# A change to a kernel

A Trainium2 kernel in raw Bass for eight cores. Each change is traced through the code before it is run; then its result is given, and at the end why.

## The inputs

From the reference program:

~~~python
kernel_name = 'mk_prb_d1_jaxref_1024_ee5abd'
def setup_inputs(seed: int = 0):
    np.random.seed(seed)
    _w = jnp.asarray
    def _L0_attn_setup():
        import jax, jax.numpy as jnp
        import numpy as np
        E = 1024
        H = 16
        D = E // H
        K = 17
        SCALE = D ** (-0.5)
        MAX_DIST = float(K // 2)
        MASK_PENALTY = 10000.0
        def _ln(x, g, b, eps=1e-05):
            mu = jnp.mean(x, axis=-1, keepdims=True)
            var = jnp.mean(jnp.square(x - mu), axis=-1, keepdims=True)
            return (x - mu) * jax.lax.rsqrt(var + eps) * g + b
        key = jax.random.key(seed)
        ks = jax.random.split(key, 6)
        def s(k, shape, std):
            return jax.random.normal(k, shape, jnp.float32) * std
        return {'x': jax.random.normal(ks[0], (4, 2048, E), jnp.float32), 'Wq': s(ks[1], (E, E), E ** (-0.5)), 'Wkv': s(ks[2], (E, 2 * E), E ** (-0.5)), 'q_g': jnp.ones((D,), jnp.float32), 'q_b': jnp.zeros((D,), jnp.float32), 'k_g': jnp.ones((D,), jnp.float32), 'k_b': jnp.zeros((D,), jnp.float32), 'Wwin': s(ks[3], (E, 2 * H), 0.1 * E ** (-0.5)), 'bwin': jnp.zeros((2 * H,), jnp.float32), 'Wout': s(ks[4], (E, E), E ** (-0.5))}
    _L0_attn_in = _L0_attn_setup()
    def _L0_ffn_setup():
        import jax, jax.numpy as jnp
        import numpy as np
        MANT_BITS = 8
        _PWL_X = jnp.linspace(-4.0, 4.0, 33, dtype=jnp.float32)
        _PWL_Y = 0.5 * _PWL_X * (1.0 + jax.lax.erf(_PWL_X / jnp.sqrt(jnp.float32(2.0))))
        def float2fix(x, mantissa_bits):
            s = jnp.float32(2.0 ** mantissa_bits)
            q = jnp.round(x * s) / s
            return x + jax.lax.stop_gradient(q - x)
        def pwlin_gelu_basic(x, mantissa_bits_in, mantissa_bits_out):
            xq = float2fix(x, mantissa_bits_in)
            y = jnp.interp(xq, _PWL_X, _PWL_Y)
            y = jnp.where(xq > 4.0, xq, jnp.where(xq < -4.0, jnp.float32(0.0), y))
            return float2fix(y, mantissa_bits_out)
        key = jax.random.key(seed)
        k_x, k_w1, k_b1, k_w2, k_b2 = jax.random.split(key, 5)
        dim, ff_dim = (1024, 4096)
        B, S = (32, 512)
        sc1 = 1.0 / np.sqrt(dim)
        sc2 = 1.0 / np.sqrt(ff_dim)
        return {'x': jax.random.normal(k_x, (B, S, dim), dtype=jnp.float32), 'w1': jax.random.uniform(k_w1, (dim, ff_dim), jnp.float32, -sc1, sc1), 'b1': jax.random.uniform(k_b1, (ff_dim,), jnp.float32, -sc1, sc1), 'w2': jax.random.uniform(k_w2, (ff_dim, dim), jnp.float32, -sc2, sc2), 'b2': jax.random.uniform(k_b2, (dim,), jnp.float32, -sc2, sc2)}
    _L0_ffn_in = _L0_ffn_setup()
    _d = {
        "L0_attn_x": _L0_attn_in["x"],
        "L0_attn_Wq": _L0_attn_in["Wq"],
        "L0_attn_Wkv": _L0_attn_in["Wkv"],
        "L0_attn_q_g": _L0_attn_in["q_g"],
        "L0_attn_q_b": _L0_attn_in["q_b"],
        "L0_attn_k_g": _L0_attn_in["k_g"],
        "L0_attn_k_b": _L0_attn_in["k_b"],
        "L0_attn_Wwin": _L0_attn_in["Wwin"],
        "L0_attn_bwin": _L0_attn_in["bwin"],
        "L0_attn_Wout": _L0_attn_in["Wout"],
        "L0_ffn_w1": _L0_ffn_in["w1"],
        "L0_ffn_b1": _L0_ffn_in["b1"],
        "L0_ffn_w2": _L0_ffn_in["w2"],
        "L0_ffn_b2": _L0_ffn_in["b2"],
    }
    _x0 = _d["L0_attn_x"]
    _d["L0_attn_x"] = jax.random.normal(jax.random.fold_in(jax.random.key(seed), 1), (4, 4096, 1024), dtype=_x0.dtype)
    del _x0
    return _d
~~~

## The kernel

This version passes the check below. Parts that the changes do not touch are left out, as marked.

~~~python
import numpy as np
import ml_dtypes
from contextlib import ExitStack
import concourse.bass as bass
import concourse.mybir as mybir
from concourse.bass_utils import run_bass_kernel_spmd
F32 = mybir.dt.float32
BF16 = mybir.dt.bfloat16
I32 = mybir.dt.int32
I16 = mybir.dt.int16
AF = mybir.ActivationFunctionType
ALU = mybir.AluOpType
AX = mybir.AxisListType
B, L, E = 4, 4096, 1024
H, D = 16, 64
F = 4096
T = 2048
NT = 16
EC = 8
FC = 32
SEC = 512
WK = 48
# ... lines 23 to 27 left out
        self.sem, self.n = sem, 0
    def step(self, ins):
        ins.then_inc(self.sem, 1)
        self.n += 1
    def join(self, eng):
        eng.wait_ge(self.sem, self.n)
def build_nc():
# ... lines 35 to 54 left out
    v_s = nc.dram_tensor("v_s", [T + 16, E], BF16, kind="Internal").ap()
# ... lines 56 to 60 left out
    with ctx:
        def psalloc(name, shape, dt):
            return ctx.enter_context(nc.psum_tensor(name, shape, dt))
        def sem(name):
            return ctx.enter_context(nc.semaphore(name))
        def at(name, off, shape, dt):
            return nc.alloc_sbuf_tensor_at(name, shape, dt, offset=SB0 + off)
        XN, OT, QT, W1A, W1B, WORK, CONST = 0, 32768, 65536, 98304, 131072, 164096, 210176
        xnT = at("xnT", XN, [128, EC * T], BF16)
# ... lines 70 to 72 left out
        wq = at("wq", OT, [128, EC * E], BF16)
        wk = at("wk", OT + 16384, [128, EC * E], BF16)
        wv = at("wv", W1A, [128, EC * E], BF16)
        width = at("width", CONST, [128, NT * H], F32)
        nshp = at("nshp", CONST + 1024, [128, NT * H], F32)
        cI = at("cI", CONST + 2048, [128, 128], BF16)
        cR = at("cR", CONST + 2304, [128, WK], BF16)
# ... lines 80 to 82 left out
        PA = psalloc("PA", [128, 2048], F32)
        PT = psalloc("PT", [128, 2048], BF16)
        PB = psalloc("PB", [128, 1024], F32)
# ... lines 86 to 89 left out
        s_w = [sem("s_wq"), sem("s_wk"), sem("s_wv")]
# ... lines 91 to 94 left out
        g_raw = sem("g_raw")
        a_raw = sem("a_raw")
# ... lines 97 to 102 stand in the diff
        p_mm = sem("p_mm")
# ... lines 104 to 113 stand in the diff
        w_th = sem("w_th")
        c_vld = [sem("c_vld%d" % i) for i in range(3)]
        c_pad = sem("c_pad")
        c_arg = sem("c_arg")
        c_tanh = sem("c_tanh")
        c_sc = sem("c_sc")
        c_lg = sem("c_lg")
# ... lines 121 to 126 left out
        c_o = sem("c_o")
# ... lines 128 to 153 left out
        vraw, graw, araw = Raw(v_raw), Raw(g_raw), Raw(a_raw)
        NCONST = 8
        LO = W1A + 16384
        xr = [at("xr%d" % i, LO + 4096 * i, [128, E], F32) for i in range(3)]
        xn = [at("xn%d" % i, LO + 12288 + 2048 * i, [128, E], BF16) for i in range(2)]
# ... lines 159 to 165 stand in the diff
        bmean = [at("bmean%d" % i, SM + 512 + 128 * i, [128, 32], F32) for i in range(2)]
        bm2 = [at("bm2%d" % i, SM + 768 + 128 * i, [128, 32], F32) for i in range(2)]
        bvar = [at("bvar%d" % i, SM + 1024 + 128 * i, [128, 32], F32) for i in range(2)]
        bsd = [at("bsd%d" % i, SM + 1280 + 128 * i, [128, 32], F32) for i in range(2)]
        brs = [at("brs%d" % i, SM + 1536 + 128 * i, [128, 32], F32) for i in range(2)]
# ... lines 171 to 177 stand in the diff
        mskt = at("mskt", SM + 3200, [128, 16], F32)
        cep = at("cep", SM + 3264, [128, 1], F32)
        qgs = at("qgs", SM + 3296, [128, 1], F32)
        qbs = at("qbs", SM + 3328, [128, 1], F32)
# ... lines 182 to 222 stand in the diff
        def tslot(e):
            return PT[:, (e % 2) * 1024:(e % 2 + 1) * 1024]
        def heads(t, np_):
            return t[0:np_, :].rearrange("p (h d) -> p h d", d=D)
        with nc.Block(no_gpsimd_drain=True) as blk:
            @blk.sync
            def _(sync):
                def x_load(t):
                    if t >= 3:
                        sync.wait_ge(x_n, t - 2)
                    if t < NT:
# ... lines 234 to 255 stand in the diff
                             in_=Wq.rearrange("(kc p) j -> p kc j", p=128)).then_inc(s_w[0], 16)
                gp.dma_start(out=wk[:].rearrange("p (kc j) -> p kc j", j=E),
                             in_=Wkv.rearrange("(kc p) j -> p kc j", p=128)[:, :, 0:E]).then_inc(s_w[1], 16)
                gp.dma_start(out=wv[:].rearrange("p (kc j) -> p kc j", j=E),
                             in_=Wkv.rearrange("(kc p) j -> p kc j", p=128)[:, :, E:2 * E]).then_inc(s_w[2], 16)
                gp.dma_start(out=wwinb[:].rearrange("p (kc j) -> p kc j", j=2 * H),
                             in_=Wwin.rearrange("(kc p) j -> p kc j", p=128)).then_inc(s_wwin, 16)
                gp.memset(cg0[:], -48.0)
                gp.memset(cg1[:], -47.75)
# ... lines 265 to 274 stand in the diff
                        gp.dma_start(out=w2b[(b - 1) * 256:b * 256, :], in_=w2[(b - 1) * 256:b * 256, :]
                                     ).then_inc(s_w2b, 16)
            @blk.vector
            def _(v):
                def x_stats(t):
# ... lines 280 to 315 stand in the diff
                    v.scalar_tensor_tensor(bvar[b % 2][0:np_, 0:w], bssq[b % 2][0:np_, 0:w], 1.0 / D, m2,
                                           ALU.mult, ALU.subtract).then_inc(p_var, 1)
                def scale(b):
                    np_, w = (128, 32) if b < 16 else (16, 16)
                    v.wait_ge(p_sd, b + 1)
                    vraw.step(v.reciprocal(brs[b % 2][0:np_, 0:w], bsd[b % 2][0:np_, 0:w]))
                    vraw.join(v)
                    for k, u in enumerate(pair_units(b)):
# ... lines 324 to 367 stand in the diff
                v.tensor_tensor(kT[:].rearrange("p (kc t) -> p kc t", t=T + 16)[:, :, T + 8:T + 16],
                                htmp[:].rearrange("p (kc r) -> p kc r", r=16)[:, :, 8:16],
                                mskt[:, 8:16].unsqueeze(1).broadcast_to([128, EC, 8]), ALU.mult)
            @blk.scalar
            def _(a):
                def x_dev(t):
# ... lines 374 to 382 stand in the diff
                    if t < NT:
                        a.activation(xnT[:].rearrange("p (kc t) -> p kc t", t=T)[:, :, t * 128:(t + 1) * 128],
                                     tslot(e).rearrange("p (kc t) -> p kc t", t=128), AF.Copy).then_inc(t_cp, 1)
# ... lines 386 to 392 stand in the diff
                        a.activation(htmp[:], tslot(e)[:, 0:128], AF.Identity, bias=kbs[:], scale=kgs[:]
                                     ).then_inc(t_cp, 1)
                    elif p == 0:
                        a.activation(qT[:, t * E:(t + 1) * E], tslot(e), AF.Identity, bias=qbs[:], scale=qgs[:]
                                     ).then_inc(t_cp, 1)
                    else:
                        a.activation(kT[:].rearrange("p (kc t) -> p kc t", t=T + 16)[:, :, 8 + t * 128:136 + t * 128],
                                     tslot(e).rearrange("p (kc t) -> p kc t", t=128), AF.Identity, bias=kbs[:],
                                     scale=kgs[:]).then_inc(t_cp, 1)
                a.dma_start(out=cI[:], in_=ident).then_inc(s_id, 16)
                for dst, src in ((cR, Rmc), (qgs, qg2), (qbs, qb2), (kgs, kg2), (kbs, kb2),
                                 (b1s, b1c), (mskt, mskin), (bwb, bwin1)):
                    a.dma_start(out=dst[:], in_=src).then_inc(s_const, 16)
# ... lines 406 to 455 stand in the diff
                    if e >= 2:
                        pe.wait_ge(t_cp, e - 1)
                    for kc in range(EC):
                        if np_ == 128:
                            ins = pe.transpose(tslot(e)[:, kc * 128:(kc + 1) * 128], src[:, kc * 128:(kc + 1) * 128], cI[:])
                        else:
                            ins = pe.transpose(tslot(e)[:, kc * 16:(kc + 1) * 16],
                                               src[0:16, kc * 128:(kc + 1) * 128], cI[0:16, 0:16])
                    ins.then_inc(t_tr, 1)
                def x_transposes(t):
                    pe.wait_ge(x_n, t + 1)
                    transposes(ev_x[t], xn[t % 2], rows_of(t))
# ... lines 468 to 485 stand in the diff
                                ins = pe.matmul(slot(i)[0:m, s * 512:(s + 1) * 512], lhs,
# ... lines 487 to 550 stand in the diff
                                     in_=Wout.rearrange("(kc p) j -> p kc j", p=128)[:, :, 0:512]
# ... lines 552 to 557 stand in the diff
                    if n < NT:
                        v.wait_ge(c_sc, n + 1)
# ... lines 560 to 567 stand in the diff
                        vraw.step(v.reduce_sum(sme[m % 2][:], hj(lg[m % 3]), AX.X))
                    if n < NT:
                        v.wait_ge(c_lg, n + 1)
# ... lines 571 to 574 left out
                    if n < NT:
                        vraw.join(v)
                        v.tensor_tensor(hj(lg[n % 3]), hj(lg[n % 3]), over_j(nmx[n % 2][:]), ALU.add).then_inc(c_sh, 1)
                    if m >= 0:
# ... lines 579 to 581 left out
                        v.tensor_tensor(
                            pn[m % 2][:].rearrange("p (c a j) -> p a c j", a=2, j=64)[:, :, :, 0:WK],
# ... lines 584 to 595 stand in the diff
                        a.activation(lg[n % 3][:], lg[n % 3][:], AF.Exp).then_inc(c_exp, 1)
                    n = it - 2
                    if 0 <= n < NT:
# ... lines 599 to 601 left out
                        a.activation(pt[n % 2][:], ptr(n), AF.Copy).then_inc(c_pt, 1)
                    n = it - 3
# ... lines 604 to 628 stand in the diff
                        if n >= 2:
                            pe.wait_ge(c_pt, n - 1)
                        for c in range(8):
                            ins = pe.transpose(ptr(n)[:, c * 128:(c + 1) * 128], pn[n % 2][:, c * 128:(c + 1) * 128],
                                               cI[:])
                        ins.then_inc(c_ptr, 1)
                    n = it - 3
                    if 0 <= n < NT:
                        pe.wait_ge(c_pt, n + 1)
                        pe.wait_ge(c_vld[n % 3], 32 * (n // 3 + 1))
                        if n >= 1:
                            pe.wait_ge(c_o, n)
                        for ci in range(8):
                            for sub in range(4):
                                for par in range(2):
# ... lines 644 to 646 left out
                                    ins = pe.matmul(PB[p0:p0 + 64, q0:q0 + 32], vw[n % 3][p0:p0 + WK, v0:v0 + 64],
# ... lines 648 to 678 left out
        def ps1(g):
            return PB[:, (g % 2) * 512:(g % 2 + 1) * 512]
# ... lines 681 to 684 left out
        with nc.Block() as blk:
            @blk.sync
            def _(sync):
                def x_load(u):
                    if u >= 2:
                        sync.wait_ge(f_rst[u % 2], 16 * (u // 2))
                    sync.dma_start(out=xe[u % 2][:], in_=xm[rows(u % 16), (u // 16) * 512:(u // 16 + 1) * 512]
                                   ).then_inc(f_xld[u % 2], 16)
# ... lines 693 to 760 left out
            def _(pe):
                for s in range(NSEC + 1):
                    for i in range(FC):
                        if s < NSEC:
                            g = FC * s + i
                            if s == 0 and i % 4 == 0:
                                pe.wait_ge(f_w1ld[i // 4], 16)
# ... lines 768 to 774 stand in the diff
                            if i % 16 == 0:
                                pe.wait_ge(s_wo[i // 16], 16)
                            if i >= 2:
                                pe.wait_ge(f_silu, i - 1)
                            wo, tt = (woA, woB)[i // 16], i % 16
                            for kc in range(EC):
                                ins = pe.matmul(pso(i), oT[:, kc * T + tt * 128:kc * T + (tt + 1) * 128],
                                                wo[:, kc * 512:(kc + 1) * 512], start=(kc == 0), stop=(kc == EC - 1))
                            ins.then_inc(f_womm, 1)
# ... lines 784 to 793 left out
                        def step(r, fc, cc):
                            return pe.matmul(ps2(r), hid[(s - 1) % 2][:, (31 - fc) * 512 + r * 128:(31 - fc) * 512 + (r + 1) * 128],
                                             w2_of(cc)[:, (fc % 2) * 512:(fc % 2 + 1) * 512],
                                             start=(fc == 0), stop=(fc == FC - 1))
# ... lines 798 to 878 left out
            def _(a):
                a.wait_ge(f_b1, 1)
                for st in range(NG + 3):
# ... lines 882 to 899 left out
                    if g < NG:
# ... lines 901 to 904 left out
                        a.activation(ghi[g % 3][:], ix[g % 3][:], AF.Gelu, bias=cg1[:], scale=1.0 / 256.0).then_inc(f_act, 1)
                    if 1 <= st <= 32:
# ... lines 907 to 910 left out
                        a.activation(att[u % 4][:], pso(u), AF.Tanh).then_inc(f_silu_t, 1)
# ... lines 912 to 915 left out
            @blk.gpsimd
# ... lines 917 to 923 stand in the diff
                    if 2 <= st < 34:
                        u = st - 2
                        gp.wait_ge(f_silu, u + 1)
                        gp.wait_ge(f_xld[u % 2], 16 * (u // 2 + 1))
                        gp.tensor_tensor(xe[u % 2][:], att[u % 4][:], xe[u % 2][:], ALU.add).then_inc(f_r, 1)
                    gp.wait_ge(f_act, g + 1)
                    gp.tensor_tensor(ghi[g % 3][:], ghi[g % 3][:], glo[g % 3][:], ALU.subtract).then_inc(f_dg, 1)
    return nc
def kernel(L0_attn_x, L0_attn_Wq, L0_attn_Wkv, L0_attn_q_g, L0_attn_q_b,
           L0_attn_k_g, L0_attn_k_b, L0_attn_Wwin, L0_attn_bwin, L0_attn_Wout,
# ... lines 934 to 940 stand in the diff
    w2v = np.ascontiguousarray(np.asarray(L0_ffn_w2, dtype=np.float32))
    qg = np.asarray(L0_attn_q_g, np.float32)
# ... lines 943 to 985 left out
~~~

## The check

Each version is built for the chip and then run in the instruction-level simulator with its race detector on. The run must end, and the outputs must be finite and agree with the reference within bounds. A version can fail by a data race, a semaphore race, a deadlock, NaN or inf, wrong values, a read of memory that it has not written, or a refusal by the build. The simulator fills memory that was never written with NaN and refuses most reads of bytes that still belong to an earlier tile.

## Change 1, to the kernel above

~~~diff
--- before.py
+++ after.py
@@ -97,6 +97,7 @@
         x_ld = [sem("x_ld%d" % i) for i in range(3)]
         x_mv = sem("x_mv")
         x_sd = sem("x_sd")
+        x_bc = sem("x_bc")
         x_n = sem("x_n")
         t_tr = sem("t_tr")
         t_cp = sem("t_cp")
@@ -104,10 +105,15 @@
         p_silu = sem("p_silu")
         p_sq = sem("p_sq")
         p_ssq = sem("p_ssq")
+        p_mean = sem("p_mean")
         p_var = sem("p_var")
         p_sd = sem("p_sd")
         p_c = sem("p_c")
         p_n = sem("p_n")
+        v_mm = sem("v_mm")
+        v_th = sem("v_th")
+        v_out = sem("v_out")
+        v_halo = sem("v_halo")
         v_st = [sem("v_st0"), sem("v_st1")]
         w_mm = sem("w_mm")
         w_in = sem("w_in")
@@ -159,7 +165,7 @@
         sv = [at("sv%d" % i, WORK + 4096 * i, [128, E], F32) for i in range(4)]
         sq = [at("sq%d" % i, WORK + 16384 + 4096 * i, [128, E], F32) for i in range(2)]
         nb = [at("nb%d" % i, WORK + 24576 + 2048 * i, [128, E], BF16) for i in range(4)]
-        vst = [at("vst%d" % i, WORK + 32768 + 2048 * i, [128, E], BF16) for i in range(2)]
+        wtmp = at("wtmp", WORK + 32768, [128, E], F32)
         SM = WORK + 36864
         bsum = [at("bsum%d" % i, SM + 128 * i, [128, 32], F32) for i in range(2)]
         bssq = [at("bssq%d" % i, SM + 256 + 128 * i, [128, 32], F32) for i in range(2)]
@@ -171,7 +177,8 @@
         xst = [at("xst%d" % i, SM + 1792 + 64 * i, [128, 16], F32) for i in range(2)]
         xsd = [at("xsd%d" % i, SM + 1920 + 32 * i, [128, 1], F32) for i in range(2)]
         xrs = [at("xrs%d" % i, SM + 1984 + 32 * i, [128, 1], F32) for i in range(2)]
-        xnhf = at("xnhf", SM + 2048, [128, EC * 16], BF16)
+        xnb = [at("xnb%d" % i, SM + 2048 + 32 * i, [128, 1], F32) for i in range(2)]
+        xnhf = at("xnhf", WORK + 44544, [128, EC * 16], BF16)
         htmp = at("htmp", SM + 2304, [128, 128], BF16)
         wwinb = at("wwinb", SM + 2560, [128, EC * 2 * H], BF16)
         bwb = at("bwb", SM + 3072, [128, 2 * H], F32)
@@ -182,41 +189,31 @@
         kgs = at("kgs", SM + 3360, [128, 1], F32)
         kbs = at("kbs", SM + 3392, [128, 1], F32)
         cex = at("cex", SM + 3424, [128, 1], F32)
-        wtmp = sq[1]
-        NU = 50
-        def unit(i):
-            if i < 12:
-                return i // 4, i % 4
-            if i < 48:
-                return i % 3, i // 3
-            return i - 47, 16
-        def pair_end(b):
-            return 2 * b + 1 if b < 4 else (3 * b + 1 if b < 16 else 48)
-        ends = {pair_end(b): b for b in range(17)}
-        ln_of = {}
-        for i in range(NU):
-            if unit(i)[0] < 2:
-                ln_of[i] = len(ln_of)
+        units = [(0, t) for t in range(4)] + [(1, t) for t in range(4)]
+        units += [(p, t) for t in range(4, 15) for p in range(2)]
+        units += [(2, 0), (0, 15), (1, 15), (1, 16)]
+        NU = len(units)
+        UW = units.index((2, 0))
+        lns = [i for i in range(NU) if i != UW]
+        ln_of = {i: l for l, i in enumerate(lns)}
+        ends = {lns[min(2 * b + 1, 32)]: b for b in range(17)}
         def pair_units(b):
-            e = pair_end(b)
-            return [e] if b == 16 else [e - 1, e]
+            return lns[2 * b:2 * b + 2]
         def rows_of(t):
             return 128 if t < NT else 16
-        def due(i):
-            if i - 4 in ends:
-                return pair_units(ends[i - 4])[0]
-            if i - 5 in ends and ends[i - 5] < 16:
-                return pair_units(ends[i - 5])[1]
-            return None
+        due = {i: [] for i in range(NU + 6)}
+        for e, b in ends.items():
+            for k, u in enumerate(pair_units(b)):
+                due[e + 4 + k].append(u)
         ev_x = {t: t for t in range(4)}
         ev_n = {}
         n_ev = 4
-        for i in range(NU + 5):
-            if i % 3 == 1 and 4 <= (i + 2) // 3 <= 16:
-                ev_x[(i + 2) // 3] = n_ev
+        for i in range(NU + 6):
+            if i % 2 == 0 and 4 <= (i + 2) // 2 <= 16:
+                ev_x[(i + 2) // 2] = n_ev
                 n_ev += 1
-            if due(i) is not None:
-                ev_n[due(i)] = n_ev
+            for u in due[i]:
+                ev_n[u] = n_ev
                 n_ev += 1
         def slot(i):
             return (PA[:, 0:1024], PA[:, 1024:2048], PB[:, 0:1024])[i % 3]
@@ -234,22 +231,8 @@
                         sync.dma_start(out=xr[t % 3][:], in_=xm[t * 128:(t + 1) * 128, :]).then_inc(x_ld[t % 3], 16)
                     else:
                         sync.dma_start(out=xr[t % 3][0:16, :], in_=xh).then_inc(x_ld[t % 3], 16)
-                for t in range(7):
+                for t in range(17):
                     x_load(t)
-                for i in range(NU):
-                    p, t = unit(i)
-                    if i % 3 == 0 and 4 <= i // 3 + 1 <= 13:
-                        x_load(i // 3 + 4)
-                    if p == 2:
-                        vs = vst[t % 2]
-                        sync.wait_ge(p_silu, i + 1)
-                        if t < NT:
-                            sync.dma_start(out=v_s[8 + t * 128:8 + (t + 1) * 128, :], in_=vs[:]).then_inc(v_st[t % 2], 16)
-                        else:
-                            sync.dma_start(out=v_s[0:8, :], in_=vs[0:8, :]).then_inc(v_st[t % 2], 16)
-                            sync.dma_start(out=v_s[T + 8:T + 16, :], in_=vs[8:16, :]).then_inc(v_st[t % 2], 16)
-                sync.wait_ge(v_st[0], 16 * 10)
-                sync.wait_ge(v_st[1], 16 * 8)
             @blk.gpsimd
             def _(gp):
                 gp.dma_start(out=wq[:].rearrange("p (kc j) -> p kc j", j=E),
@@ -265,10 +248,11 @@
                 gp.memset(cex[:], 1e-5 / 65536.0)
                 gp.memset(cep[:], 1e-5).then_inc(s_set, 1)
                 for b in range(17):
-                    gp.wait_ge(p_var, b + 1)
+                    gp.wait_ge(p_mean, b + 1)
                     for k, u in enumerate(pair_units(b)):
-                        np_ = rows_of(unit(u)[1])
+                        np_ = rows_of(units[u][1])
                         s = heads(sv[ln_of[u] % 4], np_)
+                        gp.wait_ge(p_sq, ln_of[u] + 1)
                         m = bmean[b % 2][0:np_, 16 * k:16 * k + 16]
                         gp.tensor_tensor(s, s, m.unsqueeze(2).broadcast_to([np_, H, D]), ALU.subtract).then_inc(p_c, 1)
                     if b >= 1:
@@ -280,36 +264,41 @@
                     np_ = rows_of(t)
                     xt, st = xr[t % 3][0:np_, :], xst[t % 2][0:np_, :]
                     v.wait_ge(x_ld[t % 3], 16 * (t // 3 + 1))
+                    if t >= 2:
+                        v.wait_ge(x_bc, t - 1)
                     v.bn_stats(st[:, 0:6], xt[:, 0:512])
                     vraw.step(v.bn_stats(st[:, 6:12], xt[:, 512:1024]))
                     vraw.join(v)
                     v.bn_aggr(st[:, 12:14], st[:, 0:12]).then_inc(x_mv, 1)
-                def x_norm(t):
+                def x_scale(t):
                     np_ = rows_of(t)
                     v.wait_ge(x_sd, t + 1)
+                    if t >= 2:
+                        v.wait_ge(x_n, t - 1)
                     vraw.step(v.reciprocal(xrs[t % 2][0:np_, :], xsd[t % 2][0:np_, :]))
-                    if t >= 2:
-                        v.wait_ge(t_tr, ev_x[t - 2] + 1)
                     vraw.join(v)
-                    v.tensor_scalar(xn[t % 2][0:np_, :], xr[t % 3][0:np_, :], xst[t % 2][0:np_, 12:13],
-                                    xrs[t % 2][0:np_, :], ALU.subtract, ALU.mult).then_inc(x_n, 1)
+                    v.scalar_tensor_tensor(xnb[t % 2][0:np_, :], xst[t % 2][0:np_, 12:13], -1.0, xrs[t % 2][0:np_, :],
+                                           ALU.mult, ALU.mult).then_inc(x_bc, 1)
                 def sums(i):
                     l = ln_of[i]
                     b = l // 2
-                    np_ = rows_of(unit(i)[1])
+                    np_ = rows_of(units[i][1])
                     k = 16 * (l % 2)
-                    v.wait_ge(p_silu, i + 1)
+                    v.wait_ge(p_silu, l + 1)
                     vraw.step(v.reduce_sum(bsum[b % 2][0:np_, k:k + 16], heads(sv[l % 4], np_), AX.X))
+                    if i in ends:
+                        w = k + 16
+                        if b >= 2:
+                            v.wait_ge(p_c, 2 * b - 2)
+                        vraw.join(v)
+                        v.tensor_scalar(bmean[b % 2][0:np_, 0:w], bsum[b % 2][0:np_, 0:w], 1.0 / D, None, ALU.mult
+                                        ).then_inc(p_mean, 1)
                     v.wait_ge(p_sq, l + 1)
                     v.reduce_sum(bssq[b % 2][0:np_, k:k + 16], heads(sq[l % 2], np_), AX.X).then_inc(p_ssq, 1)
                 def variance(b):
                     np_, w = (128, 32) if b < 16 else (16, 16)
                     me, m2 = bmean[b % 2][0:np_, 0:w], bm2[b % 2][0:np_, 0:w]
-                    if b >= 2:
-                        v.wait_ge(p_c, 2 * b - 2)
-                    vraw.join(v)
-                    vraw.step(v.tensor_scalar(me, bsum[b % 2][0:np_, 0:w], 1.0 / D, None, ALU.mult))
-                    vraw.join(v)
+                    v.wait_ge(p_mean, b + 1)
                     vraw.step(v.tensor_tensor(m2, me, me, ALU.mult))
                     vraw.join(v)
                     v.wait_ge(p_ssq, min(2 * b + 2, 33))
@@ -324,44 +313,46 @@
                         l = ln_of[u]
                         v.wait_ge(p_c, l + 1)
                         if l >= 4:
-                            v.wait_ge(t_tr, ev_n[pair_units((l - 4) // 2)[l % 2]] + 1)
+                            v.wait_ge(t_tr, ev_n[lns[l - 4]] + 1)
                         r = brs[b % 2][0:np_, 16 * k:16 * k + 16].unsqueeze(2).broadcast_to([np_, H, D])
                         v.tensor_tensor(heads(nb[l % 4], np_), heads(sv[l % 4], np_), r, ALU.mult).then_inc(p_n, 1)
                 x_stats(0)
                 x_stats(1)
-                x_norm(0)
+                x_scale(0)
+                x_scale(1)
                 x_stats(2)
-                x_norm(1)
                 x_stats(3)
-                x_norm(2)
-                x_norm(3)
+                x_scale(2)
+                x_scale(3)
                 v.wait_ge(s_const, 16 * NCONST)
                 v.tensor_scalar(qgs[:], qgs[:], 0.125, None, ALU.mult)
                 v.tensor_scalar(qbs[:], qbs[:], 0.125, None, ALU.mult)
                 v.tensor_scalar(b1s[:], b1s[:], 256.0, 12288.0, ALU.mult, ALU.add).then_inc(s_set, 1)
+                th = wtmp[:, 512:1024].rearrange("p (t w c a) -> p w t c a", t=NT, w=2, a=2)
                 for i in range(NU + 2):
-                    if i % 3 == 0 and 4 <= i // 3 + 1 <= 16:
-                        x_norm(i // 3 + 1)
+                    if i % 2 == 0 and 4 <= (i + 6) // 2 <= 16:
+                        x_stats((i + 6) // 2)
                     if i - 2 in ends:
                         scale(ends[i - 2])
-                    if i % 3 == 2 and 4 <= (i + 4) // 3 <= 16:
-                        x_stats((i + 4) // 3)
+                    if i == UW + 1:
+                        v.wait_ge(p_mm, UW + 1)
+                        v.scalar_tensor_tensor(wtmp[:, 0:512].rearrange("p (t w) -> p t w", w=2 * H),
+                                               slot(UW)[:, 0:512].rearrange("p (t w) -> p t w", w=2 * H), 1.0 / 256.0,
+                                               bwb[:].unsqueeze(1).broadcast_to([128, NT, 2 * H]), ALU.mult, ALU.add
+                                               ).then_inc(w_in, 1)
                     if i in ln_of:
                         sums(i)
                     if i in ends:
                         variance(ends[i])
-                v.wait_ge(w_mm, 1)
-                v.scalar_tensor_tensor(wtmp[:, 0:512].rearrange("p (t w) -> p t w", w=2 * H),
-                                       PB[:, 0:512].rearrange("p (t w) -> p t w", w=2 * H), 1.0 / 256.0,
-                                       bwb[:].unsqueeze(1).broadcast_to([128, NT, 2 * H]), ALU.mult, ALU.add
-                                       ).then_inc(w_in, 1)
-                th = wtmp[:, 512:1024].rearrange("p (t w c a) -> p w t c a", t=NT, w=2, a=2)
-                v.wait_ge(w_th, 1)
-                v.tensor_scalar(width[:].rearrange("p (t a c) -> p t c a", t=NT, a=2), th[:, 0], 4.0, 4.5,
-                                ALU.mult, ALU.add)
-                v.tensor_scalar(nshp[:].rearrange("p (t a c) -> p t c a", t=NT, a=2), th[:, 1], -2.375, -2.625,
-                                ALU.mult, ALU.add)
-                v.wait_ge(t_cp, ev_n[48] + 1)
+                    if i % 2 == 0 and 4 <= (i + 4) // 2 <= 16:
+                        x_scale((i + 4) // 2)
+                    if i == UW + 2:
+                        v.wait_ge(w_th, 1)
+                        v.tensor_scalar(width[:].rearrange("p (t a c) -> p t c a", t=NT, a=2), th[:, 0], 4.0, 4.5,
+                                        ALU.mult, ALU.add)
+                        v.tensor_scalar(nshp[:].rearrange("p (t a c) -> p t c a", t=NT, a=2), th[:, 1], -2.375, -2.625,
+                                        ALU.mult, ALU.add)
+                v.wait_ge(t_cp, ev_n[NU - 1] + 1)
                 v.tensor_tensor(kT[:].rearrange("p (kc t) -> p kc t", t=T + 16)[:, :, 0:8],
                                 htmp[:].rearrange("p (kc r) -> p kc r", r=16)[:, :, 0:8],
                                 mskt[:, 0:8].unsqueeze(1).broadcast_to([128, EC, 8]), ALU.mult)
@@ -374,9 +365,16 @@
                     np_ = rows_of(t)
                     a.wait_ge(x_mv, t + 1)
                     if t >= 2:
-                        a.wait_ge(x_n, t - 1)
+                        a.wait_ge(x_bc, t - 1)
                     a.activation(xsd[t % 2][0:np_, :], xst[t % 2][0:np_, 13:14], AF.Sqrt, bias=cex[0:np_, :],
                                  scale=1.0 / 65536.0).then_inc(x_sd, 1)
+                def x_norm(t):
+                    np_ = rows_of(t)
+                    a.wait_ge(x_bc, t + 1)
+                    if t >= 2:
+                        a.wait_ge(t_tr, ev_x[t - 2] + 1)
+                    a.activation(xn[t % 2][0:np_, :], xr[t % 3][0:np_, :], AF.Identity, bias=xnb[t % 2][0:np_, :],
+                                 scale=xrs[t % 2][0:np_, :]).then_inc(x_n, 1)
                 def x_out(t):
                     e = ev_x[t]
                     a.wait_ge(t_tr, e + 1)
@@ -386,7 +384,7 @@
                     else:
                         a.activation(xnhf[:], tslot(e)[:, 0:128], AF.Copy).then_inc(t_cp, 1)
                 def n_out(u):
-                    p, t = unit(u)
+                    p, t = units[u]
                     e = ev_n[u]
                     a.wait_ge(t_tr, e + 1)
                     if t == NT:
@@ -406,50 +404,50 @@
                 a.wait_ge(s_set, 1)
                 x_dev(0)
                 x_dev(1)
+                x_norm(0)
+                x_norm(1)
+                x_dev(2)
+                x_dev(3)
                 x_out(0)
-                x_dev(2)
                 x_out(1)
-                x_dev(3)
+                x_norm(2)
+                x_norm(3)
                 x_out(2)
                 x_out(3)
                 a.wait_ge(s_set, 2)
-                for i in range(NU + 5):
-                    if i < NU:
-                        p, t = unit(i)
-                        np_ = rows_of(t)
+                for i in range(NU + 6):
+                    if i % 2 == 1 and 4 <= (i + 3) // 2 <= 16:
+                        x_norm((i + 3) // 2)
+                    if i % 2 == 0 and 4 <= (i + 2) // 2 <= 16:
+                        x_out((i + 2) // 2)
+                    if i in ln_of:
+                        l = ln_of[i]
+                        np_ = rows_of(units[i][1])
                         a.wait_ge(p_mm, i + 1)
-                        if p < 2:
-                            l = ln_of[i]
-                            if l >= 4:
-                                a.wait_ge(p_n, l - 3)
-                            a.activation(sv[l % 4][0:np_, :], slot(i)[0:np_, :], AF.Silu, scale=1.0 / 256.0).then_inc(p_silu, 1)
-                            if l >= 2:
-                                a.wait_ge(p_ssq, l - 1)
-                            a.wait_ge(p_silu, i + 1)
-                            a.activation(sq[l % 2][0:np_, :], sv[l % 4][0:np_, :], AF.Square).then_inc(p_sq, 1)
-                        else:
-                            if t >= 2:
-                                a.wait_ge(v_st[t % 2], 16 * (t // 2))
-                            a.activation(vst[t % 2][0:np_, :].rearrange("p (a c d) -> p c a d", a=2, d=D),
-                                         slot(i)[0:np_, :].rearrange("p (c a d) -> p c a d", a=2, d=D),
-                                         AF.Silu, scale=1.0 / 256.0).then_inc(p_silu, 1)
-                    if i == NU:
+                        if l >= 4:
+                            a.wait_ge(p_n, l - 3)
+                        a.activation(sv[l % 4][0:np_, :], slot(i)[0:np_, :], AF.Silu, scale=1.0 / 256.0).then_inc(p_silu, 1)
+                        if l >= 2:
+                            a.wait_ge(p_ssq, l - 1)
+                        a.wait_ge(p_silu, l + 1)
+                        a.activation(sq[l % 2][0:np_, :], sv[l % 4][0:np_, :], AF.Square).then_inc(p_sq, 1)
+                    if i == UW + 1:
                         a.wait_ge(w_in, 1)
                         araw.step(a.activation(wtmp[:, 0:512], wtmp[:, 0:512], AF.Silu))
                         araw.join(a)
                         a.activation(wtmp[:, 512:1024], wtmp[:, 0:512], AF.Tanh, scale=0.5).then_inc(w_th, 1)
+                    for u in due[i]:
+                        n_out(u)
                     if i - 1 in ends:
                         b = ends[i - 1]
                         np_, w = (128, 32) if b < 16 else (16, 16)
                         a.wait_ge(p_var, b + 1)
+                        if b >= 2:
+                            a.wait_ge(p_n, 2 * b - 2)
                         a.activation(bsd[b % 2][0:np_, 0:w], bvar[b % 2][0:np_, 0:w], AF.Sqrt, bias=cep[0:np_, :],
                                      scale=1.0).then_inc(p_sd, 1)
-                    if i % 3 == 2 and 4 <= (i + 4) // 3 <= 16:
-                        x_dev((i + 4) // 3)
-                    if i % 3 == 1 and 4 <= (i + 2) // 3 <= 16:
-                        x_out((i + 2) // 3)
-                    if due(i) is not None:
-                        n_out(due(i))
+                    if i % 2 == 0 and 4 <= (i + 4) // 2 <= 16:
+                        x_dev((i + 4) // 2)
             @blk.tensor
             def _(pe):
                 def transposes(e, src, np_):
@@ -468,18 +466,21 @@
                 pe.wait_ge(s_id, 16)
                 for t in range(4):
                     x_transposes(t)
-                for i in range(NU + 5):
-                    if i % 3 == 1 and 4 <= (i + 2) // 3 <= 16:
-                        x_transposes((i + 2) // 3)
-                    if i < NU:
-                        p, t = unit(i)
-                        w = (wq, wk, wv)[p]
+                for i in range(NU + 6):
+                    if i % 2 == 0 and 4 <= (i + 2) // 2 <= 16:
+                        x_transposes((i + 2) // 2)
+                    if i < NU and i >= 3:
+                        if i - 3 == UW:
+                            pe.wait_ge(w_in, 1)
+                        else:
+                            pe.wait_ge(p_silu, ln_of[i - 3] + 1)
+                    if i in ln_of:
+                        p, t = units[i]
+                        w = (wq, wk)[p]
                         m = rows_of(t)
-                        if i in (0, 4, 8):
+                        if i in (0, 4):
                             pe.wait_ge(s_w[p], 16)
                         pe.wait_ge(t_cp, ev_x[t] + 1)
-                        if i >= 3:
-                            pe.wait_ge(p_silu, i - 2)
                         for kc in range(EC):
                             lhs = xnT[:, kc * T + t * 128:kc * T + (t + 1) * 128] if t < NT else xnhf[:, kc * 16:(kc + 1) * 16]
                             for s in range(2):
@@ -487,64 +488,85 @@
                                                 w[:, kc * E + s * 512:kc * E + (s + 1) * 512],
                                                 start=(kc == 0), stop=(kc == EC - 1))
                         ins.then_inc(p_mm, 1)
-                    if i == NU:
+                    if i == UW:
                         pe.wait_ge(s_wwin, 16)
-                        pe.wait_ge(p_silu, 48)
+                        pe.wait_ge(t_cp, ev_x[15] + 1)
                         for tt in range(NT):
                             for kc in range(EC):
-                                ins = pe.matmul(PB[:, tt * 32:(tt + 1) * 32], xnT[:, kc * T + tt * 128:kc * T + (tt + 1) * 128],
+                                ins = pe.matmul(slot(i)[:, tt * 32:(tt + 1) * 32], xnT[:, kc * T + tt * 128:kc * T + (tt + 1) * 128],
                                                 wwinb[:, kc * 32:(kc + 1) * 32], start=(kc == 0), stop=(kc == EC - 1))
-                        ins.then_inc(w_mm, 1)
-                    if due(i) is not None:
-                        u = due(i)
+                        ins.then_inc(p_mm, 1)
+                    for u in due[i]:
                         pe.wait_ge(p_n, ln_of[u] + 1)
-                        transposes(ev_n[u], nb[ln_of[u] % 4], rows_of(unit(u)[1]))
+                        transposes(ev_n[u], nb[ln_of[u] % 4], rows_of(units[u][1]))
         w1t = at("w1t", W1A, [128, EC * F], BF16)
         woA = at("woA", QT, [128, EC * 512], BF16)
+        W1POS = (2, 3, 0, 1, 4, 5, 6, 7)
         def w1_load(gp, q):
-            gp.dma_start(out=w1t[:, q * 4096:(q + 1) * 4096].rearrange("p (kc f) -> p kc f", f=512),
+            gp.dma_start(out=w1t[:, W1POS[q] * 4096:(W1POS[q] + 1) * 4096].rearrange("p (kc f) -> p kc f", f=512),
                          in_=w1.rearrange("(kc p) f -> p kc f", p=128)[:, :, q * 512:(q + 1) * 512]
                          ).then_inc(f_w1ld[q], 16)
         vw = [at("vw%d" % i, WORK + 4096 * i, [128, 2048], BF16) for i in range(3)]
-        dm = [at("dm%d" % i, WORK + 12288 + 3072 * i, [128, 768], F32) for i in range(3)]
-        lg = [at("lg%d" % i, WORK + 21504 + 3072 * i, [128, 768], F32) for i in range(3)]
-        pn = [at("pn%d" % i, WORK + 30720 + 2048 * i, [128, 1024], BF16) for i in range(2)]
-        pt = [at("pt%d" % i, WORK + 34816 + 2048 * i, [128, 1024], BF16) for i in range(2)]
-        nmx = [at("nmx%d" % i, WORK + 38912 + 64 * i, [128, H], F32) for i in range(2)]
-        sme = [at("sme%d" % i, WORK + 39040 + 64 * i, [128, H], F32) for i in range(2)]
-        rsm = [at("rsm%d" % i, WORK + 39168 + 64 * i, [128, H], F32) for i in range(2)]
+        dm = [at("dm%d" % i, WORK + 12288 + 3072 * i, [128, 768], F32) for i in range(2)]
+        lg = [at("lg%d" % i, WORK + 18432 + 3072 * i, [128, 768], F32) for i in range(3)]
+        pn = [at("pn%d" % i, WORK + 27648 + 2048 * i, [128, 1024], BF16) for i in range(2)]
+        pt = [at("pt%d" % i, WORK + 31744 + 2048 * i, [128, 1024], BF16) for i in range(2)]
+        nmx = [at("nmx%d" % i, WORK + 35840 + 64 * i, [128, H], F32) for i in range(2)]
+        sme = [at("sme%d" % i, WORK + 35968 + 64 * i, [128, H], F32) for i in range(2)]
+        rsm = [at("rsm%d" % i, WORK + 36096 + 64 * i, [128, H], F32) for i in range(2)]
+        vst = [at("vst%d" % i, WORK + 36224 + 2048 * i, [128, E], BF16) for i in range(2)]
+        vth = at("vth", WORK + 40320, [128, E], F32)
+        pv = PA[:, 1024:2048]
+        scores = PA[:, 0:1024]
         def hj(t):
             return t[:].rearrange("p (h j) -> p h j", j=WK)
         def over_j(t):
             return t.unsqueeze(2).broadcast_to([128, H, WK])
-        def scores(n):
-            return PA[:, (n % 2) * 1024:(n % 2 + 1) * 1024]
         def ptr(n):
             return PT[:, (n % 2) * 1024:(n % 2 + 1) * 1024]
         with nc.Block() as blk:
             @blk.sync
             def _(sync):
-                for n in range(NT):
+                def v_stored(x):
+                    if x == 0:
+                        sync.wait_ge(v_halo, 32)
+                    else:
+                        sync.wait_ge(v_st[x % 2], 16 * ((x + 1) // 2))
+                def v_load(n):
                     if n >= 3:
                         sync.wait_ge(c_av, n - 2)
                     for a in range(2):
                         sync.dma_start(out=vw[n % 3][64 * a:64 * a + WK, :].rearrange("p (s d) -> p s d", s=4),
                                        in_=bass.AP(v_s.tensor, n * 128 * E + a * 512, [[E, WK], [32 * E, 4], [1, 512]])
                                        ).then_inc(c_vld[n % 3], 16)
+                for x in range(NT + 1):
+                    sync.wait_ge(v_out, x + 1)
+                    if x == 0:
+                        sync.dma_start(out=v_s[0:8, :], in_=vst[0][0:8, :]).then_inc(v_halo, 16)
+                        sync.dma_start(out=v_s[T + 8:T + 16, :], in_=vst[0][8:16, :]).then_inc(v_halo, 16)
+                    else:
+                        sync.dma_start(out=v_s[8 + (x - 1) * 128:8 + x * 128, :], in_=vst[x % 2][:]).then_inc(v_st[x % 2], 16)
+                    if x == 2:
+                        v_stored(0)
+                        v_stored(1)
+                    if x >= 2:
+                        v_stored(x)
+                        v_load(x - 2)
+                v_load(NT - 1)
             @blk.gpsimd
             def _(gp):
                 for i in range(2):
                     gp.memset(pn[i][:], 0.0).then_inc(c_pad, 1)
                 for n in range(NT):
-                    if n >= 3:
-                        gp.wait_ge(c_lg, n - 2)
+                    if n >= 2:
+                        gp.wait_ge(c_lg, n - 1)
                     hs = slice(n * H, (n + 1) * H)
-                    graw.step(gp.tensor_tensor(hj(dm[n % 3]), cR[:].unsqueeze(1).broadcast_to([128, H, WK]),
+                    graw.step(gp.tensor_tensor(hj(dm[n % 2]), cR[:].unsqueeze(1).broadcast_to([128, H, WK]),
                                                over_j(width[:, hs]), ALU.subtract))
                     graw.join(gp)
-                    gp.tensor_tensor(hj(dm[n % 3]), hj(dm[n % 3]), over_j(nshp[:, hs]), ALU.mult).then_inc(c_arg, 1)
-                    if n in (1, 3, 5, 7):
-                        w1_load(gp, n // 2)
+                    gp.tensor_tensor(hj(dm[n % 2]), hj(dm[n % 2]), over_j(nshp[:, hs]), ALU.mult).then_inc(c_arg, 1)
+                    if n in (2, 5):
+                        w1_load(gp, n // 3)
                     if n == 8:
                         gp.wait_ge(c_sc, 4)
                         gp.dma_start(out=woA[:].rearrange("p (kc j) -> p kc j", j=512),
@@ -552,6 +574,17 @@
                                      ).then_inc(s_wo[0], 16)
             @blk.vector
             def _(v):
+                def v_silu(x):
+                    np_ = 128 if x else 16
+                    v.wait_ge(v_th, x + 1)
+                    if x == 2:
+                        v.wait_ge(v_halo, 32)
+                    elif x > 2:
+                        v.wait_ge(v_st[x % 2], 16 * ((x - 1) // 2))
+                    v.scalar_tensor_tensor(vst[x % 2][0:np_, :], vth[0:np_, :], 1.0, pv[0:np_, :],
+                                           ALU.add, ALU.mult).then_inc(v_out, 1)
+                for x in range(3):
+                    v_silu(x)
                 v.wait_ge(c_pad, 2)
                 for it in range(NT + 1):
                     n, m = it, it - 1
@@ -560,8 +593,8 @@
                         v.wait_ge(c_tanh, n + 1)
                         if n >= 3:
                             v.wait_ge(c_pn, n - 2)
-                        v.scalar_tensor_tensor(hj(lg[n % 3]), hj(dm[n % 3]), 5e3,
-                                               scores(n).rearrange("p (h j) -> p h j", j=64)[:, :, 0:WK],
+                        v.scalar_tensor_tensor(hj(lg[n % 3]), hj(dm[n % 2]), 5e3,
+                                               scores.rearrange("p (h j) -> p h j", j=64)[:, :, 0:WK],
                                                ALU.mult, ALU.add).then_inc(c_lg, 1)
                     if m >= 0:
                         v.wait_ge(c_exp, m + 1)
@@ -584,12 +617,24 @@
                             lg[m % 3][:].rearrange("p (a c j) -> p a c j", a=2, j=WK),
                             rsm[m % 2][:].rearrange("p (a c) -> p a c", a=2).unsqueeze(3).broadcast_to([128, 2, 8, WK]),
                             ALU.mult).then_inc(c_pn, 1)
+                    if it + 3 <= NT:
+                        v_silu(it + 3)
             @blk.scalar
             def _(a):
+                def v_tanh(x):
+                    np_ = 128 if x else 16
+                    a.wait_ge(v_mm, x + 1)
+                    if x >= 1:
+                        a.wait_ge(v_out, x)
+                    a.activation(vth[0:np_, :], pv[0:np_, :], AF.Tanh, scale=1.0 / 512.0).then_inc(v_th, 1)
+                for x in range(3):
+                    v_tanh(x)
                 for it in range(NT + 3):
                     if it < NT:
                         a.wait_ge(c_arg, it + 1)
-                        a.activation(dm[it % 3][:], dm[it % 3][:], AF.Tanh).then_inc(c_tanh, 1)
+                        a.activation(dm[it % 2][:], dm[it % 2][:], AF.Tanh).then_inc(c_tanh, 1)
+                    if it + 3 <= NT:
+                        v_tanh(it + 3)
                     n = it - 1
                     if 0 <= n < NT:
                         a.wait_ge(c_sh, n + 1)
@@ -604,25 +649,41 @@
                     if 0 <= n < NT:
                         a.wait_ge(c_av, n + 1)
                         a.activation(oT[:].rearrange("p (kc t) -> p kc t", t=T)[:, :, n * 128:(n + 1) * 128],
-                                     PB[:, 0:1024].rearrange("p (kc t) -> p kc t", t=128), AF.Copy, scale=0.5).then_inc(c_o, 1)
+                                     PB[:, 0:1024].rearrange("p (kc t) -> p kc t", t=128), AF.Copy, scale=0.5 / 512.0).then_inc(c_o, 1)
             @blk.tensor
             def _(pe):
+                def v_unit(x):
+                    m = 128 if x else 16
+                    if x >= 1:
+                        pe.wait_ge(v_out, x)
+                    for kc in range(EC):
+                        lhs = xnT[:, kc * T + (x - 1) * 128:kc * T + x * 128] if x else xnhf[:, kc * 16:(kc + 1) * 16]
+                        for s in range(2):
+                            ins = pe.matmul(pv[0:m, s * 512:(s + 1) * 512], lhs,
+                                            wv[:, kc * E + s * 512:kc * E + (s + 1) * 512],
+                                            start=(kc == 0), stop=(kc == EC - 1))
+                    ins.then_inc(v_mm, 1)
+                pe.wait_ge(s_w[2], 16)
+                for x in range(3):
+                    v_unit(x)
                 for it in range(NT + 3):
                     n = it
                     if n < NT:
-                        if n >= 2:
-                            pe.wait_ge(c_lg, n - 1)
+                        if n >= 1:
+                            pe.wait_ge(c_lg, n)
                         for c in range(8):
                             for sub in range(4):
                                 for par in range(2):
                                     q0 = n * E + c * 128 + 32 * sub
                                     k0 = c * (T + 16) + n * 128 + 32 * sub
                                     p0 = 64 * par
-                                    ins = pe.matmul(scores(n)[32 * sub:32 * sub + 32,
+                                    ins = pe.matmul(scores[32 * sub:32 * sub + 32,
                                                               par * 512 + c * 64:par * 512 + c * 64 + WK],
                                                     qT[p0:p0 + 64, q0:q0 + 32], kT[p0:p0 + 64, k0:k0 + WK],
                                                     start=True, stop=True)
                         ins.then_inc(c_sc, 1)
+                    if it + 3 <= NT:
+                        v_unit(it + 3)
                     n = it - 2
                     if 0 <= n < NT:
                         pe.wait_ge(c_pn, n + 1)
@@ -768,7 +829,7 @@
                             if g >= 2:
                                 pe.wait_ge(f_hm, g - 1)
                             for kc in range(EC):
-                                ins = pe.matmul(ps1(g), w1t[:, (i // 4) * 4096 + kc * 512 + (i % 4) * 128:(i // 4) * 4096 + kc * 512 + (i % 4 + 1) * 128],
+                                ins = pe.matmul(ps1(g), w1t[:, W1POS[i // 4] * 4096 + kc * 512 + (i % 4) * 128:W1POS[i // 4] * 4096 + kc * 512 + (i % 4 + 1) * 128],
                                                 xnT[:, kc * T + s * SEC:kc * T + (s + 1) * SEC], start=(kc == 0), stop=(kc == EC - 1))
                             ins.then_inc(f_w1mm, 1)
                         if s == 0:
@@ -917,7 +978,7 @@
             def _(gp):
                 gp.dma_start(out=woB[:].rearrange("p (kc j) -> p kc j", j=512),
                              in_=Wout.rearrange("(kc p) j -> p kc j", p=128)[:, :, 512:1024]).then_inc(s_wo[1], 16)
-                for q in range(4, 8):
+                for q in range(2, 8):
                     w1_load(gp, q)
                 for st in range(NG):
                     g = st
@@ -934,7 +995,8 @@
            L0_ffn_w1, L0_ffn_b1, L0_ffn_w2, L0_ffn_b2):
     x = np.ascontiguousarray(np.asarray(L0_attn_x, dtype=np.float32))
     Wqv = np.ascontiguousarray(np.asarray(L0_attn_Wq, dtype=np.float32))
-    Wkvv = np.ascontiguousarray(np.asarray(L0_attn_Wkv, dtype=np.float32))
+    Wkvv = np.array(L0_attn_Wkv, dtype=np.float32)
+    Wkvv[:, E:] = Wkvv[:, E:].reshape(E, H // 2, 2, D).transpose(0, 2, 1, 3).reshape(E, E)
     Wwinv = np.ascontiguousarray(np.asarray(L0_attn_Wwin, dtype=np.float32))
     Woutv = np.ascontiguousarray(np.asarray(L0_attn_Wout, dtype=np.float32))
     w1v = np.ascontiguousarray(np.asarray(L0_ffn_w1, dtype=np.float32))
~~~

### Trace

**1. Hunks in order.**
- New semaphores x_bc, p_mean, v_mm, v_th, v_out, v_halo.
- Block 1 SBUF: vst leaves; wtmp gets its own bytes; xnb is added at SM+2048; xnhf moves to WORK+44544.
- Unit list: 34 entries, V projections gone, UW=30 is the window projection; due, ev_x and ev_n are rebuilt.
- Sync only loads x. GpSimd waits on p_mean and p_sq instead of p_var.
- Vector: x_scale replaces x_norm, and the mean moves into sums. Scalar: takes x_norm. PE: new waits.
- Block 2: dm has two slots, one scores buffer, V units in PA banks 2-3, v_s stores and loads interleaved. W1POS permutes w1t.
- Scale becomes 0.5/512, and the host permutes Wkv's V columns.

**2. Space.** wtmp is WORK+32768..36864, and nb ends at 32768. xrs ends at SM+2048; xnb takes 64 bytes, and htmp starts at SM+2304. xnhf is 44544..44800, below CONST at WORK+46080. In block 2, dm ends at 18432, lg at 27648, pn at 31744, pt at 35840, rsm at 36224, vst at 40320 and vth at 44416. The live xnhf is untouched. The SM scalars under vst are block 1 operands in the printed code.

**3. x pipeline.** Does anything overwrite xst, xsd, xrs, xnb or xr too early?
- x_stats(t) waits `x_bc, t - 1`, so x_scale(t-2) has read xst; that x_scale waited x_sd, so Scalar has read it too. x_dev(t) has the same x_bc wait for xsd.
- x_scale(t) waits `x_n, t - 1`, covering Scalar's reads of xrs and xnb.
- x_load(t) waits x_n t-2, so x_norm(t-3) is done, and that followed its stats.
- xn waits t_tr of ev_x[t-2].

The reciprocal is joined before xnb's instruction reads xrs. The identity x·r + (−mean·r) equals the old expression.

**4. Loop timing of x.** For t=4: x_stats at Vector i=2, x_dev at Scalar i=4, x_scale at Vector i=4 (after sums), x_norm at i=5, transposes and x_out at i=6, use at i=8. For t=16: 26, 28, 28, 29, 30, use at i=33. UW at 30 needs x_out(15), from i=28. Does x_scale(4) wait on a later Scalar instruction? It needs x_n 3, given before the loop. No cycle here.

**5. Units.** lns has 33 entries; e_b = 2b+1 to b=14, then 32 and 33. pair_units(16)=[33]. due[5]=[0], due[6]=[1], due[36]=[31], due[37]=[32,33], so NU+6=40 trips suffice. PE and Scalar both take the x event before due[i], matching the numbering, so t_tr and t_cp values name the right events. Two events in due[37] only alternate tslots, each with its t_cp wait.

**6. Mean moved early.** GpSimd subtracts in place in sv. Who still reads sv? The sum reductions are joined before p_mean; Square is covered by `gp.wait_ge(p_sq, ln_of[u] + 1)`. bmean's rewrite waits p_c 2b-2, both subtractions of b-2. variance waits p_mean before reading me. bsd's rewrite waits p_n 2b-2. For b=15, Vector's variance is at i=32, after scale(13) at 29, so bvar has been consumed. b=16 uses 16 rows and 16 columns, consistently.

**7. Deadlock in block 1.** Scalar's sv wait at l=4 is p_n 1: scale(0) at Vector i=3 needs Scalar's Sqrt at i=2, p_c 1 and 2, and sums through unit 2. All are earlier. scale(14) at Vector 31 needs transposes from due[29] and due[30], whose PE steps precede i=31. scale(15) at 34 needs due[31], due[32]; scale(16) at 35 needs due[33]. These close as well.

**8. Window unit.** Slot(30) is PA's first two banks. PE i=33 reuses that slot and waits w_in; i=31 and 32 use other slots. p_mm still counts all 34, and Vector waits 31. p_silu now counts by l, and PE uses ln_of[i-3]+1. Scalar's work at i=31 waits w_in, which Vector issues before sums(31); Vector reads th at i=32 after w_th. The 16 sequential groups in one bank never interleave, so clearing bits harms no finished group, as the Trainium skill's PSUM page describes.

**9. V arithmetic.** pv = 256z. `(tanh(pv/512)+1)*pv` = 512·silu(z), and 0.5/512 removes the factor. The instruction reads one PSUM tensor (pv) and one SBUF tensor (vth); the skill's PSUM page allows one PSUM input. The host reshape (c,a,d)→(a,c,d) reproduces the removed activation's reordering; np.array makes a private copy.

**10. V buffers.** pv is banks 2-3 and scores banks 0-1, so does any engine pair collide? PE waits `v_out, x`; Scalar waits v_mm; Vector waits v_th. Scores are rewritten after `c_lg, n`. vth is rewritten after v_out x. vst: x=2 waits v_halo 32, x=3 waits v_st[1]≥16, x=4 v_st[0]≥16, x=5 v_st[1]≥32; each counts the last store from that slot. No two stores on one v_st overlap.

**11. DRAM.** v_load(n) reads rows 128n..128n+143. Unit x=n+2 ends at row 8+128(n+2)-1, so the last needed rows lie in x=n+2, stored before `v_load(x - 2)`. At x=2 the halo and x=1 are waited too. v_load(15) reads to row 2063: the bottom halo, waited. v_stored targets: x=3 is 32, x=4 is 32, both full counts. Waiting for the completion semaphore is what the skill's DMA page asks for.

**12. Block 2 deadlock.** Sync at x=5 stalls in v_load(3) on c_av 1, which is AV(0) at PE it=3. Before it, PE needs v_out 6, i.e. v_silu(5), which needs store x=3: already done. At the same x, store 5 precedes the stall. In general AV(x-6), at PE trip x-3, needs v_out x and thus store x-3, before the stall at x. Vector trip it waits c_exp for it-1, behind v_tanh(it+3), behind v_unit(it+3), which needs v_silu(it+2) from Vector's previous trip. At the end v_load(15) needs AV(12), at PE trip 15. No ring forms. A few pn/pt wait lines are left out.

**13. dm, weights.** GpSimd waits `c_lg, n - 1`, so lg(n-2) has read the slot. wv is waited by `pe.wait_ge(s_w[2], 16)`. w1 pieces 0 and 1 go to positions 2 and 3, the dead xr/xn bytes; wv's positions 0, 1 and the upper half are filled in block 3, and PE indexes by W1POS with per-piece waits. woA's four 2 KiB slices still match c_sc 4.

**14. Weighing.** No printed line leaves an unordered access or a circular wait. The riskiest new access is the v_load read of v_s while stores continue, closed by v_stored(x) ahead of v_load(x-2). Next is the in-place subtraction before p_var, closed by the p_sq wait. The forecast is a pass, with residual risk in the omitted lines.

Verdict before the run: it passes the check (chance of passing: 84 in 100).

### Result

The version passed the check.

## Why change 1 passed

A near version failed with a data race:

~~~text
RaceCondition: Single-core race (core 0)
WRITE(sv1_63) without proper synchronization with prior op READ(sv1_63) which is Activation instruction #25, but this WRITE is only synchronized with Activation instructions through #24.
Prior Instruction I-873 : ACT Activation out=[dt.float32@sq1_67_set:[[1024, 128], [1, 1024]]] in=[dt.float32@sv1_63_set:[[1024, 128], [1, 1024]], 0, 1, 0] func=ActivationFunctionType.Square  update:S[p_sq]++1
Current Instruction I-152 :  PL TensorTensor out=[dt.float32@sv1_63_set:[[1024, 128], [1, 1024]]] in=[dt.float32@sv1_63_set:[[1024, 128], [1, 1024]], dt.float32@bmean0_77_set+16:[[32, 128], [1, 16], [0, 64]]] op=AluOpType.subtract  update:S[p_c]++1
~~~

From that version to this one:

~~~diff
--- before.py
+++ after.py
@@ -253,4 +253,5 @@
                         np_ = rows_of(units[u][1])
                         s = heads(sv[ln_of[u] % 4], np_)
+                        gp.wait_ge(p_sq, ln_of[u] + 1)
                         m = bmean[b % 2][0:np_, 16 * k:16 * k + 16]
                         gp.tensor_tensor(s, s, m.unsqueeze(2).broadcast_to([np_, H, D]), ALU.subtract).then_inc(p_c, 1)
~~~

Moving the mean early is where this change is most fragile. GpSimd used to wait `p_var`, which Vector raised only after `p_ssq`, itself raised after each unit's `p_sq`. Now it waits `p_mean`, raised inside `sums` after the second unit's `bsum` reduction but ahead of that unit's `v.wait_ge(p_sq, l + 1)`. The first unit of the pair is covered, because Vector had already waited its `p_sq`; the second, or the only unit of the last batch, is not. `gp.wait_ge(p_sq, ln_of[u] + 1)` closes it: Scalar's Square must finish reading `sv` before the in-place subtract.

The near version lacks exactly that line. Its message pairs `I-873`, Square reading `sv1`, with `I-152`, GpSimd's subtract writing `sv1` with `bmean0` at +16, the second half of a pair. Likely this is l=1: counting Scalar's nine DMA issues, its Silu is #24 and its Square #25, so GpSimd was ordered behind the Silu only, through `p_silu` and `p_mean`.

The rule comes from the message: a write must be ordered after the earlier read on another engine. The architecture page agrees that engines order only through semaphores. The kernel before the change was protected by `gp.wait_ge(p_var, b + 1)`.

The trace in hindsight. The forecast was right. Step 6 decided it: it asked who still reads `sv` and quoted the `p_sq` wait that the near version lacks. Step 14 ranked this second, behind `v_load`.

Step 12's "In general" sentence follows the wrong AV: "AV(x-6), at PE trip x-3", with "v_out x and thus store x-3", is one short of what the stall at x waits for. `v_load(x - 2)` waits `c_av` x-4, so AV(x-5), at PE trip x-2; trips up to there need `v_out` x+1 and store x-2. Its own x=5 example gives these values, and store x-2 still precedes the stall.

The pass settles the block 2 cycle and space doubts for the simulator. Step 12 leaned on left-out pn/pt waits. Whether the order holds on a chip is not run.

To carry over. When a wait is replaced by an earlier-raised semaphore so that an in-place write starts sooner, list every reader that the old wait covered through its chain, and check each unit of a batch, the last one above all, for a wait that still covers it.
